# A change to a kernel

A Trainium2 kernel in raw Bass. Each change is traced through the code before it is run; then its result is given, and at the end why.

## The inputs

From the reference program:

~~~python
kernel_name = 'mk_adaln_ffn_d1_seqx_r8_1f7107'
~~~

The reference program's inputs, by name, type and shape:

~~~text
x: float32 [32, 32, 256]
itok_B_1_198: int32 [32]
L0_cond_weights: float32 [200, 32, 32]
L0_ffn_gate_w: float32 [256, 8]
L0_ffn_w1: float32 [8, 256, 1024]
L0_ffn_b1: float32 [8, 1024]
L0_ffn_w2: float32 [8, 1024, 256]
L0_ffn_b2: float32 [8, 256]
L0_ffn_wd: float32 [8, 256, 32]
L0_ffn_wu: float32 [8, 32, 256]
L0_ffn_sw1: float32 [256, 1024]
L0_ffn_sb1: float32 [1024]
L0_ffn_sw2: float32 [1024, 256]
L0_ffn_sb2: float32 [256]
L0_ffn_swd: float32 [256, 32]
L0_ffn_swu: float32 [32, 256]
~~~

## The kernel

This version passes the check below. Parts that the changes do not touch are left out, as marked.

~~~python
from contextlib import ExitStack
import concourse.bass as bass
from concourse import mybir
F32 = mybir.dt.float32
F32R = mybir.dt.float32r
BF16 = mybir.dt.bfloat16
I32 = mybir.dt.int32
U32 = mybir.dt.uint32
ALU = mybir.AluOpType
ACT = mybir.ActivationFunctionType
AX_X = mybir.AxisListType.X
P = 128
B, C, D = 32, 32, 256
T = B * C
NT = T // P
SPT = P // C
E, K = 8, 2
H = 4 * D
RANK = 32
CAP = int(T * 1.25 / E)
SLOTS = K * CAP
SHARED_SCALE = 0.2
KD = D // P
NF = H // P
HT = NF + 1
HALF = T // 2
HTILES = HALF // P
QUARTER = HALF // 2
QTILES = QUARTER // P
EARLY = HTILES + QTILES
LAST = E + 2
ROW = D + 4
VALUES = 3
ST = (SLOTS + P - 1) // P
ST_ROWS = [min(P, SLOTS - s * P) for s in range(ST)]
CHUNKS = 4
LATE_LO = 1
FC = H // CHUNKS
FT = NF // CHUNKS
FEW = 2 * P + P // 4
STEP = P // 8
COUNT_AT = 4
MAP_AT = 2
TOKENS_AFTER = (3, 4, 5, 6)
ROWS_FROM = E // 2
STEPS_AT = (2, 4)
SIZES = [FEW - STEP * sum(r >= s for s in STEPS_AT) for r in range(E)]
WARM_UP = 6
ON_DVE, ON_ACT, ON_POOL = ((1, 0), (1, 1), (0, 0)), ((0, 3), (0, 2), (1, 3)), ((0, 1), (1, 2))
OUT_OF_REACH = -1.0e30
PAST_END = float(1 << 20)
N_BIAS1, N_SBIAS1 = E * NF, NF
N_BIAS = N_BIAS1 + N_SBIAS1
LOW = 3 * RANK
LOW_GATE = LOW + 2 * E
def build(nc, x, itok, cond_w, gate_w, w1, b1, w2, b2, wd, wu, sw1, sb1, sw2, sb2, swd, swu, out, slot_rows, cond_rows):
    with ExitStack() as ctx:
        def sb(name, shape, dt=F32):
            return ctx.enter_context(nc.sbuf_tensor(name, shape, dt))
        def bank(name):
            return ctx.enter_context(nc.psum_tensor(name, [P, 512], F32))
        def sem(name):
            return ctx.enter_context(nc.semaphore(name))
        hid_ps = [bank(f"hid_ps{i}") for i in range(3)]
        y_ps = [bank(f"y_ps{i}") for i in range(2)]
        turn_ps = [bank(f"turn_ps{i}") for i in range(2)]
        row_ps = bank("row_ps")
        ident = sb("ident", [P, P])
        before = sb("before", [P, P], BF16)
# ... lines 70 to 108 left out
        at_place = sb("at_place", [P, NT, K, P], F32R)
# ... lines 110 to 113 left out
        slot_src = sb("slot_src", [P, E, ST], I32)
# ... lines 115 to 119 left out
        warm_act = sb("warm_act", [P, 1])
# ... lines 121 to 124 left out
        base = sb("base", [P, NT, D])
        xct_h = sb("xct_h", [P, KD, T], F32R)
        xct_l = sb("xct_l", [P, KD, T], F32R)
# ... lines 128 to 133 left out
        y_t = sb("y_t", [P, KD, SLOTS])
        y_flat = y_t[:, :, :].rearrange("p k n -> p (k n)")
        keyed = y_flat[:, 0:NT * K * E * ST].rearrange("p (t k e s) -> p t k e s", t=NT, k=K, e=E)
        y_row = sb("y_row", [P, ST, D])
        w1_raw = sb("w1_raw", [P, KD, H])
        wd_raw = sb("wd_raw", [P, KD, RANK])
# ... lines 140 to 145 left out
        w2_h = [sb(f"w2_h{i}", [P, NF, D], F32R) for i in range(2)]
        w2_l = [sb(f"w2_l{i}", [P, NF, D], F32R) for i in range(2)]
        wu_s = [sb(f"wu_s{i}", [P, D], F32R) for i in range(2)]
        gelu_f = sb("gelu_f", [P, 3, HALF])
        scores = token_row[0:2 * E, :, :].rearrange("p t f -> p (t f)")[:, 0:T]
        xct_f = base[:, :, :].rearrange("p t f -> p (t f)").rearrange("p (k n) -> p k n", k=KD)
        cond_t = gelu_f[0:C, :, :].rearrange("p r n -> p (r n)")[:, 0:C * B]
        hid_h = sb("hid_h", [P, NF, HALF], F32R)
        hid_l = sb("hid_l", [P, NF, HALF], F32R)
        low_s = sb("low_s", [P, HALF], F32R)
        itok_in = sem("itok_in")
        x_loaded = [sem(f"x_loaded{h}") for h in range(2)]
        gate_in = sem("gate_in")
        biases_in = sem("biases_in")
        w1_in = sem("w1_in")
        wd_in = sem("wd_in")
        w2_in = sem("w2_in")
# ... lines 163 to 165 left out
        slots_in = [sem(f"slots_in{i}") for i in range(2)]
# ... lines 167 to 169 left out
        combined = sem("combined")
# ... lines 171 to 186 left out
        low_ready = sem("low_ready")
# ... lines 188 to 206 left out
        map_made = sem("map_made")
        used_known = sem("used_known")
        w1_hi = sem("w1_hi")
        w1_lo = sem("w1_lo")
        wd_hi = sem("wd_hi")
        wd_lo = sem("wd_lo")
        w2_hi = sem("w2_hi")
        w2_lo = sem("w2_lo")
        wu_hi = sem("wu_hi")
        wu_lo = sem("wu_lo")
        hid_made = sem("hid_made")
        hid_gelu = sem("hid_gelu")
        hid_split = sem("hid_split")
        y_made = sem("y_made")
        base_done = sem("base_done")
        sums_back = sem("sums_back")
        y_copied = sem("y_copied")
        y_turned = sem("y_turned")
        y_weighted = sem("y_weighted")
        slots_turned = sem("slots_turned")
        slots_hi = sem("slots_hi")
        slots_lo = sem("slots_lo")
        side_math = sem("side_math")
        slots_sided = sem("slots_sided")
        x_v = x.rearrange("b c f -> (b c) f").rearrange("(t p) f -> p t f", p=P)
        out_v = out[0:T, :].rearrange("(t p) f -> p t f", p=P)
        spare_v = out[T:T + SLOTS, :].rearrange("(p j) f -> p j f", p=64)
        cond_v = cond_w.rearrange("s c d -> s (c d)")
        cond_dc = cond_g[:, :].rearrange("b (c d) -> b d c", c=C)
        diag_v = cond_t.rearrange("c (d t g) -> c g t d", d=C, g=SPT)
        sw1_v = sw1.rearrange("(k p) f -> p k f", p=P)
        swd_v = swd.rearrange("(k p) r -> p k r", p=P)
        sw2_v = sw2.rearrange("(t p) f -> p t f", p=P)
        x_rows = slot_rows.rearrange("a b -> (a b)")[0:T * D].rearrange("(t f) -> t f", f=D)
        x_rows_v = x_rows.rearrange("(t p) f -> p t f", p=P)
        w1_v = w1.rearrange("e (k p) f -> e p k f", p=P)
        w2_v = w2.rearrange("e (t p) f -> e p t f", p=P)
        wd_v = wd.rearrange("e (k p) r -> e p k r", p=P)
        def hid_count(u, j):
            return u * HT + (j + 1)
        def diag_part(half, g):
            d = slice(half * (C // 2), (half + 1) * (C // 2))
            return cond_diag[g * C:(g + 1) * C, :, g * C + d.start:g * C + d.stop], diag_v[:, g, :, d]
        def hid_before(v):
            return v * HT
        def wd_pair(v, par):
# ... lines 253 to 259 left out
        def hid_ring(u):
            return [hid_ps[2], y_ps[1], y_ps[0], hid_ps[0], hid_ps[1], turn_ps[1]] if u == 0 else hid_ps
        def hid_bank(u, j):
            return row_ps if u == 1 and j == 0 else hid_ring(u)[j % len(hid_ring(u))]
        token_bank = [hid_bank(0, j) for j in TOKENS_AFTER]
        rows_bank = [y_ps[0], y_ps[1], row_ps]
        rows_tiles = [ST - 1] + list(range(ST - 1))
        TURNED_AT = 2
        def y_before(v):
            return EARLY + sum(KD if e < ROWS_FROM else ST for e in range(v - 2))
        block = ctx.enter_context(nc.Block())
        @block.sync
        def _(sp):
            at_rank = {}
            def load_first(v):
                if v == 1:
                    sp.wait_ge(order_known, 1)
                if v <= E:
                    e = at_rank[v] = sp.value_load(order[0:1, v - 1:v], min_val=0, max_val=E - 1)
                sp.wait_ge(w1_lo, v * CHUNKS)
                sp.dma_start(w1_raw[:, :, :], w1_v[e] if v <= E else sw1_v).then_inc(w1_in, 16)
                sp.wait_ge(wd_lo, v)
                sp.dma_start(wd_raw[:, :, :], wd_v[e] if v <= E else swd_v).then_inc(wd_in, 16)
                sp.wait_ge(wu_lo, v)
                for g in range(3):
                    sp.dma_start(wu_raw[g * RANK:(g + 1) * RANK, :], wu[e] if v <= E else swu).then_inc(wu_in, 16)
                sp.dma_start(wu_raw[LOW:LOW + 2, :],
                             (b2[e] if v <= E else sb2).partition_broadcast(2)).then_inc(wu_in, 16)
            def load_second(v):
                sp.wait_ge(w2_lo, v * CHUNKS)
                sp.dma_start(w2_raw[:, :, :], w2_v[at_rank[v]] if v <= E else sw2_v).then_inc(w2_in, 16)
            sp.dma_start(itok_col[:, :], itok.rearrange("(b a) -> b a", a=1)).then_inc(itok_in, 16)
            sp.dma_start(x_in[:, 0:HTILES, :], x_v[:, 0:HTILES, :]).then_inc(x_loaded[0], 16)
            sp.dma_start(gate_raw[:, :, :], gate_w.rearrange("(k p) e -> p k e", p=P)).then_inc(gate_in, 16)
            sp.dma_start(wd_raw[:, :, :], swd_v).then_inc(wd_in, 16)
            sp.wait_ge(cond_in, 16)
            sp.dma_start(x_in[:, HTILES:NT, :], x_v[:, HTILES:NT, :]).then_inc(x_loaded[1], 16)
            sp.dma_start(w1_raw[:, :, 0:H // 2], sw1_v[:, :, 0:H // 2]).then_inc(w1_in, 16)
            sp.dma_start(w1_raw[:, :, H // 2:H], sw1_v[:, :, H // 2:H]).then_inc(w1b_in, 16)
            sp.dma_start(w2_raw[:, :, :], sw2_v).then_inc(w2_in, 16)
            for g in range(3):
                sp.dma_start(wu_raw[g * RANK:(g + 1) * RANK, :], swu).then_inc(wu_in, 16)
            sp.wait_ge(rows_zero, 1)
            sp.dma_start(wu_raw[LOW:LOW + 2, :], sb2.partition_broadcast(2)).then_inc(wu_in, 16)
            for h in range(2):
                sp.wait_ge(rows_copied, (h + 1) * NT // 4)
                half = slice(h * HTILES, (h + 1) * HTILES)
                sp.dma_start(x_rows_v[:, half, :], token_row[:, half, :]).then_inc(x_rows_out[h], 16)
            load_first(1)
            load_second(1)
            sp.wait_ge(empty_made, 1)
            sp.dma_start(spare_v, empty_row[0:64, :].unsqueeze(1).to_broadcast([64, SLOTS // 64, D])).then_inc(spare_out, 16)
            sp.wait_ge(x_loaded[1], 16)
            sp.dma_start(out_v[:, EARLY:NT, :], x_in[:, EARLY:NT, :]).then_inc(base_out, 16)
            sp.wait_ge(base_done, HTILES)
            sp.dma_start(out_v[:, 0:HTILES, :], base[:, 0:HTILES, :]).then_inc(base_out, 16)
            load_first(2)
            load_second(2)
            sp.wait_ge(base_done, EARLY)
            sp.dma_start(out_v[:, HTILES:EARLY, :], base[:, HTILES:EARLY, :]).then_inc(base_out, 16)
            for v in range(3, E + 2):
                load_first(v)
                load_second(v)
            sp.wait_ge(spare_out, 16)
            sp.wait_ge(combined, 16 * ST * E)
            sp.dma_start(base[:, EARLY:NT, :], out_v[:, EARLY:NT, :]).then_inc(sums_back, 16)
            for t in range(EARLY, NT):
                sp.wait_ge(base_done, t + 1)
                sp.dma_start(out_v[:, t:t + 1, :], base[:, t:t + 1, :]).then_inc(base_out, 16)
            sp.wait_ge(base_out, 16 * (3 + QTILES))
        @block.gpsimd
        def _(pool):
# ... lines 332 to 341 left out
            pool.iota(rank_of[:, :, :], pattern=[[0, NT], [-1, E]], base=E, channel_multiplier=0,
                      allow_small_or_imprecise_dtypes=True).then_inc(consts, 1)
            pool.wait_ge(consts, 2)
            pool.affine_select(out=before[:, :], in_=ones[:, :], compare_op=ALU.is_gt, fill=0.0, base=0,
# ... lines 346 to 356 left out
            pool.iota(row_of[:, :, :], pattern=[[1, E], [0, E]], base=0, channel_multiplier=0,
                      allow_small_or_imprecise_dtypes=True).then_inc(consts, 1)
            pool.iota(col_of[:, :, :], pattern=[[0, E], [1, E]], base=0, channel_multiplier=0,
                      allow_small_or_imprecise_dtypes=True).then_inc(consts, 1)
            def wd_hi_part(v, par):
                if v >= 2:
                    pool.wait_ge(hid_made, hid_before(v))
                pool.wait_ge(wd_in, 16 * (v + 1))
                pool.tensor_copy(wd_pair(v, par)[0], wd_raw[:, :, :].unsqueeze(2).to_broadcast(
                    [P, KD, 3, RANK])).then_inc(wd_hi, 1)
            def wu_hi_part(v, par):
                if v >= 2:
                    pool.wait_ge(y_made, y_before(v))
                pool.wait_ge(wu_in, 64 * (v + 1))
                pool.tensor_copy(wu_s[par][:, :], wu_raw[:, :]).then_inc(wu_hi, 1)
            def gather(e, par):
                if e >= 2:
                    pool.wait_ge(slots_turned, (e - 1) * KD)
                for s in range(ST):
                    n = ST_ROWS[s]
                    pool.indirect_dma_start(
                        out=slot_in[par][0:n, s, :], out_offset=None, in_=x_rows,
                        in_offset=bass.IndirectOffsetOnAxis(ap=slot_src[0:n, e, s:s + 1].bitcast(U32),
                                                            axis=0)).then_inc(slots_in[par], 16)
            def combine(e, par):
                pool.wait_ge(y_weighted, e * ST + 1)
                if e > 0:
                    pool.wait_ge(combined, e * (16 * ST))
                for i, s in enumerate(rows_tiles if e >= ROWS_FROM else range(ST)):
                    n = ST_ROWS[s]
                    if i > 0:
                        pool.wait_ge(y_weighted, e * ST + i + 1)
                    pool.indirect_dma_start(
                        out=out, out_offset=bass.IndirectOffsetOnAxis(ap=slot_tok[0:n, e, s:s + 1].bitcast(U32), axis=0),
                        in_=y_row[0:n, s, :], in_offset=None,
                        compute_op=ALU.add).then_inc(combined, 16)
            wd_hi_part(0, 0)
            pool.wait_ge(wd_hi, 1)
# ... lines 395 to 429 left out
                for i, s in enumerate(STEPS_AT):
                    ins = pool.tensor_scalar(steps_down[:, i, :], rank_at[:, :], float(s), float(STEP), ALU.is_ge, ALU.mult)
                ins.then_inc(rank_ready, 1)
            rank_experts()
            wd_hi_part(1, 1)
            wu_hi_part(1, 1)
            pool.wait_ge(slots_sided, 1)
            for h in range(2):
                pool.wait_ge(x_rows_out[h], 16)
            gather(0, 0)
            pool.wait_ge(slots_in[0], 16 * ST)
            gather(1, 1)
            def period(e, par):
                if e + 2 < E:
                    gather(e + 2, par)
                wd_hi_part(e + 2, par)
                wu_hi_part(e + 2, par)
                if e == 1:
                    pool.wait_ge(base_out, 48)
                    pool.wait_ge(spare_out, 16)
                if e > 0:
                    combine(e - 1, 1 - par)
# ... lines 452 to 455 left out
        def _(act):
# ... lines 457 to 459 left out
            def w1_chunk(v, par, c):
                if c == 0:
                    act.wait_ge(w1_in, 16 * (v + 1))
                act.activation(w1_h[par][:, :, c * FC:(c + 1) * FC], w1_raw[:, :, c * FC:(c + 1) * FC],
                               ACT.Copy).then_inc(w1_hi, 1)
            def w2_chunk(v, par, c):
                if c == 0:
                    act.wait_ge(w2_in, 16 * (v + 1))
                    if v >= 2:
                        act.wait_ge(y_made, y_before(v))
                act.activation(w2_h[par][:, c * FT:(c + 1) * FT, :], w2_raw[:, c * FT:(c + 1) * FT, :],
                               ACT.Copy).then_inc(w2_hi, 1)
# ... lines 472 to 486 left out
            def copy_rows(b):
                act.wait_ge(rows_made, b + 1)
                act.activation(token_row[:, 2 * b:2 * b + 2, :],
                               token_bank[b][:, :].rearrange("p (t f) -> p t f", t=2), ACT.Copy).then_inc(rows_copied, 1)
# ... lines 491 to 500 left out
            def gelu_tile(u, j, n, bias):
                act.wait_ge(hid_made, made_count(u, j))
                if u == 1 and j == 0:
                    act.wait_ge(y_made, HTILES)
                if u == 0 and j < 3:
                    pass
                else:
                    act.wait_ge(hid_split, hid_count(u, j) - 3)
                src = hid_bank(u, j)
                if j == 0:
                    act.activation(gelu_f[2 * RANK:3 * RANK, 0, 0:n], src[2 * RANK:3 * RANK, 0:n], ACT.Gelu)
                    act.activation(low_s[0:LOW, 0:n], src[0:LOW, 0:n], ACT.Gelu).then_inc(hid_gelu, 1)
                else:
                    act.activation(gelu_f[:, j % 3, 0:n], src[:, 0:n], ACT.Gelu, bias=bias(j - 1))
                    act.activation(hid_h[:, j - 1, 0:n], src[:, 0:n], ACT.Gelu, bias=bias(j - 1)).then_inc(hid_gelu, 1)
            def slots_hi_part():
                for k in range(KD):
                    act.activation(xs_h[:, k, :], turn_ps[k][:, 0:SLOTS], ACT.Copy).then_inc(slots_hi, 1)
            shared_bias = lambda f: bias_t[:, N_BIAS1 + f:N_BIAS1 + f + 1]
            for j in range(HT):
# ... lines 521 to 528 left out
                    act.activation(used_raw[:, :, :], turn_ps[0][:, NT * K * E:(NT + 1) * K * E].rearrange(
                        "p (k e) -> p k e", k=K), ACT.Copy).then_inc(used_copied, 1)
            for b in range(NT // 2):
                copy_rows(b)
            act.wait_ge(centred, 1)
            act.activation(expd[:, :, :], expd[:, :, :], ACT.Exp).then_inc(expd_made, 1)
            for j in range(HT):
                gelu_tile(1, j, QUARTER, shared_bias)
            for c in range(CHUNKS):
                w1_chunk(1, 1, c)
            for c in range(CHUNKS):
                w2_chunk(1, 1, c)
                if c == 0:
                    act.wait_ge(slots_turned, KD)
                    slots_hi_part()
            act.wait_ge(bias_sorted, 1)
            def period(e, par):
                for j in range(HT):
                    gelu_tile(e + 2, j, SLOTS, lambda f: bias_s[:, e, f:f + 1])
                for c in range(CHUNKS):
                    w1_chunk(e + 2, par, c)
                    if c == 1 and e < E - 1:
                        act.wait_ge(slots_turned, e * KD + 2 * KD)
                        slots_hi_part()
                for c in range(CHUNKS):
                    w2_chunk(e + 2, par, c)
                for m in range(KD if e < ROWS_FROM else 0):
                    act.wait_ge(y_made, y_before(e + 2) + (m + 1))
                    act.activation(y_t[:, m, :], y_ps[m][:, 0:SLOTS], ACT.Copy).then_inc(y_copied, 1)
            for e in range(E):
                period(e, e % 2)
            for j in range(HT):
                gelu_tile(LAST, j, QUARTER, shared_bias)
        @block.vector
        def _(dve):
            dve.memset(warm_act[:, :], 0.0).then_inc(warm_set, 1)
            dve.memset(wu_raw[LOW:P, :], 0.0).then_inc(rows_zero, 1)
            dve.memset(cond_diag[:, :, :], 0.0).then_inc(diag_zero, 1)
            dve.memset(less_high[:, :], 0.0)
            dve.memset(low_s[LOW:P, :].bitcast(F32), 0.0).then_inc(low_ready, 1)
            dve.wait_ge(low_ready, 1)
            dve.memset(less_high[RANK:2 * RANK, :], -1.0)
            dve.memset(less_high[LOW:LOW + 1, :], -1.0)
            dve.memset(low_s[LOW:LOW + 2, :].bitcast(F32), 1.0).then_inc(low_ready, 1)
            def w1_chunk(c, par, v):
                dve.wait_ge(w1_hi, v * CHUNKS + c + 1)
                cols = slice(c * FC, (c + 1) * FC)
                dve.tensor_tensor(w1_l[par][:, :, cols], w1_raw[:, :, cols], w1_h[par][:, :, cols].bitcast(F32),
                                  ALU.subtract).then_inc(w1_lo, 1)
            def w2_chunk(c, par, v):
                dve.wait_ge(w2_hi, v * CHUNKS + c + 1)
                rows = slice(c * FT, (c + 1) * FT)
                dve.tensor_tensor(w2_l[par][:, rows, :], w2_raw[:, rows, :], w2_h[par][:, rows, :].bitcast(F32),
                                  ALU.subtract).then_inc(w2_lo, 1)
            def wd_part(par, v):
                dve.wait_ge(wd_hi, v + 1)
                hi, lo = wd_pair(v, par)
                dve.tensor_tensor(lo, wd_raw[:, :, :].unsqueeze(2).to_broadcast([P, KD, 3, RANK]), hi.bitcast(F32),
                                  ALU.subtract).then_inc(wd_lo, 1)
            def wu_part(par, v):
                dve.wait_ge(wu_hi, v + 1)
                dve.wait_ge(low_ready, 2)
                dve.scalar_tensor_tensor(out=wu_s[par][:, :], in0=wu_s[par][:, :].bitcast(F32), scalar=less_high[:, 0:1],
                                         in1=wu_raw[:, :], op0=ALU.mult, op1=ALU.add).then_inc(wu_lo, 1)
            def split_tile(u, j, n):
                dve.wait_ge(hid_gelu, hid_count(u, j))
                if j == 0:
                    lo = slice(2 * RANK, 3 * RANK)
                    dve.tensor_tensor(low_s[lo, 0:n], gelu_f[lo, 0, 0:n], low_s[lo, 0:n].bitcast(F32),
                                      ALU.subtract).then_inc(hid_split, 1)
                else:
                    dve.tensor_tensor(hid_l[:, j - 1, 0:n], gelu_f[:, j % 3, 0:n], hid_h[:, j - 1, 0:n].bitcast(F32),
                                      ALU.subtract).then_inc(hid_split, 1)
# ... lines 602 to 621 left out
            def copy_scores(h):
                dve.wait_ge(hid_made, made_count(h, 0))
                dve.tensor_copy(scores[:, h * HALF:(h + 1) * HALF], hid_bank(h, 0)[LOW:LOW_GATE, :]).then_inc(scores_copied, 1)
# ... lines 625 to 632 left out
            def step(ins):
                steps[0] += 1
                ins.then_inc(route, 1)
                dve.wait_ge(route, steps[0])
            def over_e(ap):
                return ap.unsqueeze(2).to_broadcast([P, NT, E])
# ... lines 639 to 653 left out
            def centre():
                dve.tensor_tensor(expd[:, :, 0:E], logits[:, :, :], over_e(top[0][:, :]), ALU.subtract)
                dve.tensor_tensor(expd[:, :, E], top[1][:, :], top[0][:, :], ALU.subtract).then_inc(centred, 1)
# ... lines 657 to 699 left out
            def value_tokens():
# ... lines 701 to 704 left out
                                      values[:, :, k, :].unsqueeze(3).to_broadcast([P, NT, VALUES, E * ST]),
                                      ALU.mult).then_inc(keyed_made, 1)
                step(dve.tensor_tensor(used_by[:, :], used[:, 0, :], used[:, 1, :], ALU.add))
                for i in range(len(STEPS_AT)):
                    step(dve.tensor_tensor(used_by[:, :], used_by[:, :], steps_down[:, i, :], ALU.add))
                dve.tensor_reduce(most_used[:, :], used_by[:, :], AX_X, ALU.max).then_inc(used_known, 1)
            def sort_biases():
                picks = y_t[:, :, :].rearrange("p k n -> p (k n)")[:, 0:E * NF * E].rearrange("p (r f e) -> p r f e", r=E, f=NF)
                dve.tensor_tensor(picks, bias_t[:, 0:N_BIAS1].rearrange("p (e f) -> p f e", e=E).unsqueeze(1).to_broadcast(
                    [P, E, NF, E]), has_rank[:, :, :].unsqueeze(2).to_broadcast([P, E, NF, E]), ALU.mult).then_inc(bias_picked, 1)
                dve.wait_ge(bias_picked, 1)
                dve.tensor_reduce(bias_s[:, :, :], picks, AX_X, ALU.add).then_inc(bias_sorted, 1)
            def side_data():
                dve.wait_ge(map_made, 1)
                turned = turn_ps[1][:, 0:VALUES * E * ST].rearrange("p (v e s) -> p v e s", v=VALUES, e=E)
                token = turned[:, 0, :, :]
                dve.tensor_scalar(slot_src[:, :, :], token, -1.0, 0.0, ALU.add, ALU.max)
                dve.tensor_scalar(slot_free[:, :, :], token, 0.0, None, ALU.is_equal).then_inc(side_math, 1)
                dve.tensor_copy(slot_w[:, :, :], turned[:, 1, :, :]).then_inc(side_math, 1)
                dve.wait_ge(side_math, 2)
                dve.tensor_tensor(slot_row[:, :, :], slot_free[:, :, :], spare_row[:, :, :], ALU.mult).then_inc(side_math, 1)
                dve.tensor_tensor(slot_w[:, :, :], slot_w[:, :, :], turned[:, 2, :, :], ALU.add)
                dve.wait_ge(side_math, 3)
                dve.scalar_tensor_tensor(out=slot_tok[:, :, :], in0=token, scalar=-1.0, in1=slot_row[:, :, :],
                                         op0=ALU.add, op1=ALU.add).then_inc(slots_sided, 1)
            def shared_row(t):
                dve.wait_ge(y_made, t + 1)
                dve.scalar_tensor_tensor(out=base[:, t, :], in0=y_ps[t % 2][:, 0:D], scalar=SHARED_SCALE,
                                         in1=x_in[:, t, :], op0=ALU.mult, op1=ALU.add).then_inc(base_done, 1)
            def slots_lo_part(e):
                for k in range(KD):
                    dve.wait_ge(slots_hi, e * KD + (k + 1))
                    dve.tensor_tensor(xs_l[:, k, :], turn_ps[k][:, 0:SLOTS], xs_h[:, k, :].bitcast(F32),
                                      ALU.subtract).then_inc(slots_lo, 1)
            def weigh_rows(e, par):
                if e > 0:
                    dve.wait_ge(combined, e * (16 * ST))
                dve.wait_ge(slots_sided, 1)
                for s in range(ST):
                    n = ST_ROWS[s]
                    dve.wait_ge(y_turned, e * ST + (1 if s == 0 else ST))
                    src = y_ps[0][0:n, 0:D] if s == 0 else row_ps[0:n, (s - 1) * D:s * D]
                    dve.tensor_scalar(y_row[0:n, s, :], src, slot_w[0:n, e, s:s + 1], None,
                                      ALU.mult).then_inc(y_weighted, 1)
            def weigh_made(e):
                dve.wait_ge(combined, e * (16 * ST))
                dve.wait_ge(slots_sided, 1)
                for i, s in enumerate(rows_tiles):
                    n = ST_ROWS[s]
                    dve.wait_ge(y_made, y_before(e + 2) + (i + 1))
                    dve.tensor_scalar(y_row[0:n, s, :], rows_bank[s][0:n, 0:D], slot_w[0:n, e, s:s + 1], None,
                                      ALU.mult).then_inc(y_weighted, 1)
            choose(0)
            choose(1)
# ... lines 759 to 785 left out
                split_tile(1, j, QUARTER)
                if j == MAP_AT:
                    side_data()
                if j == MAP_AT + 2:
                    wd_part(1, 1)
                    wu_part(1, 1)
            for c in range(CHUNKS):
                w1_chunk(c, 1, 1)
            w2_chunk(0, 1, 1)
            shared_row(HTILES)
            slots_lo_part(0)
            sort_biases()
            shared_row(HTILES + 1)
            w2_chunk(1, 1, 1)
            w2_chunk(2, 1, 1)
            w2_chunk(3, 1, 1)
            def period(e, par, rows=True):
                for j in range(HT):
                    split_tile(e + 2, j, SLOTS)
                    if rows and j == 3:
                        if e - 1 < ROWS_FROM:
                            weigh_rows(e - 1, 1 - par)
                        else:
                            weigh_made(e - 1)
                    if rows and 2 <= j < LATE_LO + 2:
                        w2_chunk(CHUNKS - LATE_LO - 2 + j, 1 - par, e + 1)
                for c in range(CHUNKS):
                    w1_chunk(c, par, e + 2)
                    if c == 1:
                        wd_part(par, e + 2)
                        wu_part(par, e + 2)
                        if e < E - 1:
                            slots_lo_part(e + 1)
                for c in range(CHUNKS - LATE_LO):
                    w2_chunk(c, par, e + 2)
            period(0, 0, rows=False)
            for e in range(1, E):
                period(e, e % 2)
            def last_row(t):
                dve.wait_ge(y_made, y_before(LAST) + (t - EARLY + 1))
                dve.wait_ge(sums_back, 16)
                dve.scalar_tensor_tensor(out=base[:, t, :], in0=y_ps[t % 2][:, 0:D], scalar=SHARED_SCALE,
                                         in1=base[:, t, :], op0=ALU.mult, op1=ALU.add).then_inc(base_done, 1)
            weigh_made(E - 1)
            for j in range(HT):
                split_tile(LAST, j, QUARTER)
                if j == 2:
                    w2_chunk(CHUNKS - 1, 1, E + 1)
            for t in range(EARLY, NT):
                last_row(t)
        @block.tensor
        def _(pe):
            def three(out_ap, l_h, l_l, r_h, r_l, start, stop):
                pe.matmul(out_ap, l_h, r_h, start=start, stop=False)
                pe.matmul(out_ap, l_h, r_l, start=False, stop=False)
                return pe.matmul(out_ap, l_l, r_h, start=False, stop=stop)
# ... lines 842 to 846 left out
            pe.wait_ge(biases_in, 32)
            pe.transpose(row_ps[:, 0:N_BIAS], bias_rows[0:N_BIAS, :], ident[0:N_BIAS, 0:N_BIAS]).then_inc(bias_turned, 1)
            for h in range(2):
                pe.wait_ge(diag_dve, len(ON_DVE))
# ... lines 851 to 885 left out
            def hidden(u, j, par, v, x_h, x_l, cols, n):
                if j > 0 and (j - 1) % FT == 0:
                    pe.wait_ge(w1_lo, v * CHUNKS + ((j - 1) // FT + 1))
                if j == 0:
                    pe.wait_ge(wd_lo, v + 1)
                if u < 2 and j == 0:
                    pe.wait_ge(gate_lo, 1)
                    pe.wait_ge(xct_lo, (u + 1) * KD)
                elif u > 0 or j >= len(hid_ring(0)):
                    pe.wait_ge(hid_gelu, hid_count(u, j) - len(hid_ring(u)))
                m = P if j > 0 else LOW if u > 1 else LOW_GATE
                dst = hid_bank(u, j)[0:m, 0:n]
                for k in range(KD):
                    if j == 0 and u < 2:
                        l_h, l_l = low_gate_h[:, k, :], low_gate_l[:, k, :]
                    elif j == 0:
                        l_h, l_l = (w[:, k, :, :].rearrange("p g r -> p (g r)") for w in (wd_h[par], wd_l[par]))
                    else:
                        l_h, l_l = (w[:, k, (j - 1) * P:j * P] for w in (w1_h[par], w1_l[par]))
                    ins = three(dst, l_h, l_l, x_h[:, k, cols], x_l[:, k, cols], k == 0, k == KD - 1)
                ins.then_inc(hid_made, 1)
            def shared_out(h, t):
                n = h * HTILES + t
                if t == 0:
                    pe.wait_ge(wu_lo, 1)
                    pe.wait_ge(hid_split, h * HT + 1)
                if n >= 2:
                    pe.wait_ge(base_done, n - 1)
                elif n == 0:
                    pe.wait_ge(hid_gelu, hid_count(0, HT - 1))
                dst = y_ps[n % 2][:, 0:D]
                cols = slice(t * P, (t + 1) * P)
                pe.matmul(dst, low_s[:, cols], wu_s[0][:, :], start=True, stop=False)
                for f in range(NF):
                    if n == 0 and f % FT == 0:
                        pe.wait_ge(w2_lo, f // FT + 1)
                    if t == 0:
                        pe.wait_ge(hid_split, h * HT + (f + 2))
                    ins = three(dst, hid_h[:, f, cols], hid_l[:, f, cols], w2_h[0][:, f, :], w2_l[0][:, f, :],
                                False, f == NF - 1)
                ins.then_inc(y_made, 1)
            def expert_out(e, m, par, size):
                v = e + 1
                if m == 0:
                    pe.wait_ge(w2_lo, v * CHUNKS + CHUNKS)
                    pe.wait_ge(wu_lo, v + 1)
                    if e == 0:
                        pe.wait_ge(base_done, EARLY)
                    else:
                        pe.wait_ge(y_weighted, e * ST)
                dst = y_ps[m][:, 0:size]
                cols = slice(m * P, (m + 1) * P)
                pe.wait_ge(hid_split, hid_count(e + 2, 0))
                pe.matmul(dst, wu_s[par][:, cols], low_s[:, 0:size], start=True, stop=False)
                for f in range(NF):
                    if m == 0:
                        pe.wait_ge(hid_split, hid_count(e + 2, f + 1))
                    ins = three(dst, w2_h[par][:, f, cols], w2_l[par][:, f, cols], hid_h[:, f, 0:size],
                                hid_l[:, f, 0:size], False, f == NF - 1)
                ins.then_inc(y_made, 1)
            def rows_out(e, par, size):
                v = e + 1
                pe.wait_ge(w2_lo, v * CHUNKS + CHUNKS)
                pe.wait_ge(wu_lo, v + 1)
                pe.wait_ge(y_weighted, e * ST)
                pe.wait_ge(hid_split, hid_count(e + 2, 0))
                tiles = [s for s in rows_tiles if size > s * P]
                if ST - 1 not in tiles:
                    pe.matmul(rows_bank[ST - 1][0:ST_ROWS[ST - 1], 0:D], low_s[:, (ST - 1) * P:SLOTS], wu_s[par][:, :],
                              start=True, stop=True).then_inc(y_made, 1)
                for s in tiles:
                    n = min(P, size - s * P)
                    dst = rows_bank[s][0:n, 0:D]
                    cols = slice(s * P, s * P + n)
                    pe.matmul(dst, low_s[:, cols], wu_s[par][:, :], start=True, stop=False)
                    for f in range(NF):
                        if s == tiles[0]:
                            pe.wait_ge(hid_split, hid_count(e + 2, f + 1))
                        ins = three(dst, hid_h[:, f, cols], hid_l[:, f, cols], w2_h[par][:, f, :], w2_l[par][:, f, :],
                                    False, f == NF - 1)
                    ins.then_inc(y_made, 1)
            def turn_slots(e, par, tiles):
                pe.wait_ge(slots_in[par], (e // 2 + 1) * 16 * ST)
                if e == 0:
                    pe.wait_ge(consts, 11)
                    pe.wait_ge(slots_sided, 1)
                else:
                    pe.wait_ge(slots_lo, e * KD)
                for k in range(KD):
                    for s in range(tiles):
                        ins = pe.transpose(turn_ps[k][:, s * P:(s + 1) * P], slot_in[par][:, s, k * P:(k + 1) * P],
                                           ident[:, :])
                    ins.then_inc(slots_turned, 1)
            def turn_results(e):
                pe.wait_ge(y_copied, e * KD + 1)
                if e > 0:
                    pe.wait_ge(y_weighted, e * ST)
                for m in range(KD):
                    if m > 0:
# ... lines 985 to 1020 left out
                    for b in range(NT // 2):
                        make_rows(b)
                for t in range(HTILES if h == 0 else QTILES):
                    shared_out(h, t)
                    if h == 1 and t == 0:
                        turn_slots(0, 0, ST)
            def experts(sizes):
                for e, size in enumerate(sizes):
                    other = (e + 1) % 2
                    pe.wait_ge(slots_lo, (e + 1) * KD)
                    for j in range(HT):
                        hidden(e + 2, j, other, e + 1, xs_h, xs_l, slice(0, size), size)
                        if 0 < e <= ROWS_FROM and j == TURNED_AT:
                            turn_results(e - 1)
                    if e < E - 1:
                        turn_slots(e + 1, other, (sizes[e + 1] + P - 1) // P)
                    if e < ROWS_FROM:
                        for m in range(KD):
                            expert_out(e, m, other, size)
                    else:
                        rows_out(e, other, size)
            pe.wait_ge(used_known, 1)
            most = pe.value_load(most_used[0:1, 0:1], min_val=0, max_val=SLOTS)
            with pe.If(most <= FEW):
                experts(SIZES)
            with pe.Else():
                experts([SLOTS] * E)
            for j in range(HT):
                hidden(LAST, j, 1, E + 1, xct_h, xct_l, slice(HALF + QUARTER, T), QUARTER)
            pe.wait_ge(w2_lo, (E + 2) * CHUNKS)
            pe.wait_ge(wu_lo, E + 2)
            pe.wait_ge(y_weighted, E * ST)
            pe.wait_ge(hid_split, hid_count(LAST, 0))
            for t in range(QTILES):
                dst = y_ps[(EARLY + t) % 2][:, 0:D]
                cols = slice(t * P, (t + 1) * P)
                pe.matmul(dst, low_s[:, cols], wu_s[1][:, :], start=True, stop=False)
                for f in range(NF):
                    if t == 0:
                        pe.wait_ge(hid_split, hid_count(LAST, f + 1))
                    ins = three(dst, hid_h[:, f, cols], hid_l[:, f, cols], w2_h[1][:, f, :], w2_l[1][:, f, :],
                                False, f == NF - 1)
                ins.then_inc(y_made, 1)
_INS = ["x", "itok_B_1_198", "L0_cond_weights", "L0_ffn_gate_w", "L0_ffn_w1", "L0_ffn_b1", "L0_ffn_w2", "L0_ffn_b2",
        "L0_ffn_wd", "L0_ffn_wu", "L0_ffn_sw1", "L0_ffn_sb1", "L0_ffn_sw2", "L0_ffn_sb2", "L0_ffn_swd", "L0_ffn_swu"]
def kernel(**inputs):
    import numpy as np
    import concourse.bacc as bacc
    from concourse.bass_utils import run_bass_kernel_spmd
    nc = bacc.Bacc("TRN2", target_bir_lowering=False, num_devices=1)
    arrays, args = {}, []
    for name in _INS:
        a = np.ascontiguousarray(inputs[name])
        arrays[f"in_{name}"] = a
        args.append(nc.dram_tensor(f"in_{name}", a.shape, mybir.dt.from_np(a.dtype), kind="ExternalInput").ap())
    out = nc.dram_tensor("out_rows", (T + SLOTS, D), F32, kind="ExternalOutput").ap()
    slot_rows = nc.dram_tensor("slot_rows", (E * SLOTS, ROW), F32, kind="Internal").ap()
    cond_rows = nc.dram_tensor("cond_rows", (B, C * C), F32, kind="Internal").ap()
    build(nc, *args, out, slot_rows, cond_rows)
    r = run_bass_kernel_spmd(nc, [arrays], core_ids=[0])
    return r.results[0]["out_rows"][0:T].reshape(B, C, D)
~~~

## The check

Each version is built for the chip and then run in the instruction-level simulator with its race detector on. The run must end, and the outputs must be finite and agree with the reference within bounds. A version can fail by a data race, a semaphore race, a deadlock, NaN or inf, wrong values, a read of memory that it has not written, or a refusal by the build. The simulator fills memory that was never written with NaN and refuses most reads of bytes that still belong to an earlier tile.

## Change 1, to the kernel above

~~~diff
--- before.py
+++ after.py
@@ -33,6 +33,9 @@
 VALUES = 3
 ST = (SLOTS + P - 1) // P
 ST_ROWS = [min(P, SLOTS - s * P) for s in range(ST)]
+LEAST = K * T // E
+TILES = [ST] * (E - 1) + [LEAST // P]
+SCATTERS = sum(TILES)
 CHUNKS = 4
 LATE_LO = 1
 FC = H // CHUNKS
@@ -46,7 +49,7 @@
 STEPS_AT = (2, 4)
 SIZES = [FEW - STEP * sum(r >= s for s in STEPS_AT) for r in range(E)]
 WARM_UP = 6
-ON_DVE, ON_ACT, ON_POOL = ((1, 0), (1, 1), (0, 0)), ((0, 3), (0, 2), (1, 3)), ((0, 1), (1, 2))
+ON_DVE, ON_ACT, ON_POOL = ((1, 0), (1, 1)), ((0, 3), (0, 2), (1, 3)), ((0, 1), (0, 0), (1, 2))
 OUT_OF_REACH = -1.0e30
 PAST_END = float(1 << 20)
 N_BIAS1, N_SBIAS1 = E * NF, NF
@@ -153,6 +156,7 @@
         hid_h = sb("hid_h", [P, NF, HALF], F32R)
         hid_l = sb("hid_l", [P, NF, HALF], F32R)
         low_s = sb("low_s", [P, HALF], F32R)
+        low_last = at_place[:, 0, :, :].rearrange("p k c -> p (k c)")
         itok_in = sem("itok_in")
         x_loaded = [sem(f"x_loaded{h}") for h in range(2)]
         gate_in = sem("gate_in")
@@ -217,6 +221,8 @@
         hid_made = sem("hid_made")
         hid_gelu = sem("hid_gelu")
         hid_split = sem("hid_split")
+        low_last_gelu = sem("low_last_gelu")
+        low_last_made = sem("low_last_made")
         y_made = sem("y_made")
         base_done = sem("base_done")
         sums_back = sem("sums_back")
@@ -227,6 +233,7 @@
         slots_hi = sem("slots_hi")
         slots_lo = sem("slots_lo")
         side_math = sem("side_math")
+        sources_known = sem("sources_known")
         slots_sided = sem("slots_sided")
         x_v = x.rearrange("b c f -> (b c) f").rearrange("(t p) f -> p t f", p=P)
         out_v = out[0:T, :].rearrange("(t p) f -> p t f", p=P)
@@ -243,7 +250,7 @@
         w2_v = w2.rearrange("e (t p) f -> e p t f", p=P)
         wd_v = wd.rearrange("e (k p) r -> e p k r", p=P)
         def hid_count(u, j):
-            return u * HT + (j + 1)
+            return u * HT + (j + 1) - (1 if u == LAST else 0)
         def diag_part(half, g):
             d = slice(half * (C // 2), (half + 1) * (C // 2))
             return cond_diag[g * C:(g + 1) * C, :, g * C + d.start:g * C + d.stop], diag_v[:, g, :, d]
@@ -263,10 +270,11 @@
             return row_ps if u == 1 and j == 0 else hid_ring(u)[j % len(hid_ring(u))]
         token_bank = [hid_bank(0, j) for j in TOKENS_AFTER]
         rows_bank = [y_ps[0], y_ps[1], row_ps]
-        rows_tiles = [ST - 1] + list(range(ST - 1))
+        def rows_tiles(e):
+            return [ST - 1] * (TILES[e] == ST) + list(range(ST - 1))
         TURNED_AT = 2
         def y_before(v):
-            return EARLY + sum(KD if e < ROWS_FROM else ST for e in range(v - 2))
+            return EARLY + sum(KD if e < ROWS_FROM else TILES[e] for e in range(v - 2))
         block = ctx.enter_context(nc.Block())
         @block.sync
         def _(sp):
@@ -276,15 +284,16 @@
                     sp.wait_ge(order_known, 1)
                 if v <= E:
                     e = at_rank[v] = sp.value_load(order[0:1, v - 1:v], min_val=0, max_val=E - 1)
-                sp.wait_ge(w1_lo, v * CHUNKS)
-                sp.dma_start(w1_raw[:, :, :], w1_v[e] if v <= E else sw1_v).then_inc(w1_in, 16)
-                sp.wait_ge(wd_lo, v)
-                sp.dma_start(wd_raw[:, :, :], wd_v[e] if v <= E else swd_v).then_inc(wd_in, 16)
+                if v <= E:
+                    sp.wait_ge(wd_lo, v)
+                    sp.dma_start(wd_raw[:, :, :], wd_v[e]).then_inc(wd_in, 16)
                 sp.wait_ge(wu_lo, v)
                 for g in range(3):
                     sp.dma_start(wu_raw[g * RANK:(g + 1) * RANK, :], wu[e] if v <= E else swu).then_inc(wu_in, 16)
                 sp.dma_start(wu_raw[LOW:LOW + 2, :],
                              (b2[e] if v <= E else sb2).partition_broadcast(2)).then_inc(wu_in, 16)
+                sp.wait_ge(w1_lo, v * CHUNKS)
+                sp.dma_start(w1_raw[:, :, :], w1_v[e] if v <= E else sw1_v).then_inc(w1_in, 16)
             def load_second(v):
                 sp.wait_ge(w2_lo, v * CHUNKS)
                 sp.dma_start(w2_raw[:, :, :], w2_v[at_rank[v]] if v <= E else sw2_v).then_inc(w2_in, 16)
@@ -321,7 +330,7 @@
                 load_first(v)
                 load_second(v)
             sp.wait_ge(spare_out, 16)
-            sp.wait_ge(combined, 16 * ST * E)
+            sp.wait_ge(combined, 16 * SCATTERS)
             sp.dma_start(base[:, EARLY:NT, :], out_v[:, EARLY:NT, :]).then_inc(sums_back, 16)
             for t in range(EARLY, NT):
                 sp.wait_ge(base_done, t + 1)
@@ -372,7 +381,7 @@
             def gather(e, par):
                 if e >= 2:
                     pool.wait_ge(slots_turned, (e - 1) * KD)
-                for s in range(ST):
+                for s in range(TILES[e]):
                     n = ST_ROWS[s]
                     pool.indirect_dma_start(
                         out=slot_in[par][0:n, s, :], out_offset=None, in_=x_rows,
@@ -382,7 +391,7 @@
                 pool.wait_ge(y_weighted, e * ST + 1)
                 if e > 0:
                     pool.wait_ge(combined, e * (16 * ST))
-                for i, s in enumerate(rows_tiles if e >= ROWS_FROM else range(ST)):
+                for i, s in enumerate(rows_tiles(e) if e >= ROWS_FROM else range(ST)):
                     n = ST_ROWS[s]
                     if i > 0:
                         pool.wait_ge(y_weighted, e * ST + i + 1)
@@ -433,7 +442,7 @@
             rank_experts()
             wd_hi_part(1, 1)
             wu_hi_part(1, 1)
-            pool.wait_ge(slots_sided, 1)
+            pool.wait_ge(sources_known, 1)
             for h in range(2):
                 pool.wait_ge(x_rows_out[h], 16)
             gather(0, 0)
@@ -442,7 +451,8 @@
             def period(e, par):
                 if e + 2 < E:
                     gather(e + 2, par)
-                wd_hi_part(e + 2, par)
+                if e + 2 <= E:
+                    wd_hi_part(e + 2, par)
                 wu_hi_part(e + 2, par)
                 if e == 1:
                     pool.wait_ge(base_out, 48)
@@ -532,6 +542,7 @@
                 copy_rows(b)
             act.wait_ge(centred, 1)
             act.activation(expd[:, :, :], expd[:, :, :], ACT.Exp).then_inc(expd_made, 1)
+            act.activation(warm_act[:, :], warm_act[:, :], ACT.Gelu)
             for j in range(HT):
                 gelu_tile(1, j, QUARTER, shared_bias)
             for c in range(CHUNKS):
@@ -541,6 +552,10 @@
                 if c == 0:
                     act.wait_ge(slots_turned, KD)
                     slots_hi_part()
+            last_cols = slice(QUARTER, 2 * QUARTER)
+            act.wait_ge(map_made, 1)
+            act.activation(base[2 * RANK:LOW, NT - 1, :], row_ps[2 * RANK:LOW, last_cols], ACT.Gelu)
+            act.activation(low_last[0:LOW, :], row_ps[0:LOW, last_cols], ACT.Gelu).then_inc(low_last_gelu, 1)
             act.wait_ge(bias_sorted, 1)
             def period(e, par):
                 for j in range(HT):
@@ -557,7 +572,7 @@
                     act.activation(y_t[:, m, :], y_ps[m][:, 0:SLOTS], ACT.Copy).then_inc(y_copied, 1)
             for e in range(E):
                 period(e, e % 2)
-            for j in range(HT):
+            for j in range(1, HT):
                 gelu_tile(LAST, j, QUARTER, shared_bias)
         @block.vector
         def _(dve):
@@ -708,17 +723,18 @@
                 for i in range(len(STEPS_AT)):
                     step(dve.tensor_tensor(used_by[:, :], used_by[:, :], steps_down[:, i, :], ALU.add))
                 dve.tensor_reduce(most_used[:, :], used_by[:, :], AX_X, ALU.max).then_inc(used_known, 1)
-            def sort_biases():
-                picks = y_t[:, :, :].rearrange("p k n -> p (k n)")[:, 0:E * NF * E].rearrange("p (r f e) -> p r f e", r=E, f=NF)
+            picks = y_flat[:, 0:E * NF * E].rearrange("p (r f e) -> p r f e", r=E, f=NF)
+            def pick_biases():
                 dve.tensor_tensor(picks, bias_t[:, 0:N_BIAS1].rearrange("p (e f) -> p f e", e=E).unsqueeze(1).to_broadcast(
                     [P, E, NF, E]), has_rank[:, :, :].unsqueeze(2).to_broadcast([P, E, NF, E]), ALU.mult).then_inc(bias_picked, 1)
+            def sort_biases():
                 dve.wait_ge(bias_picked, 1)
                 dve.tensor_reduce(bias_s[:, :, :], picks, AX_X, ALU.add).then_inc(bias_sorted, 1)
             def side_data():
                 dve.wait_ge(map_made, 1)
                 turned = turn_ps[1][:, 0:VALUES * E * ST].rearrange("p (v e s) -> p v e s", v=VALUES, e=E)
                 token = turned[:, 0, :, :]
-                dve.tensor_scalar(slot_src[:, :, :], token, -1.0, 0.0, ALU.add, ALU.max)
+                dve.tensor_scalar(slot_src[:, :, :], token, -1.0, 0.0, ALU.add, ALU.max).then_inc(sources_known, 1)
                 dve.tensor_scalar(slot_free[:, :, :], token, 0.0, None, ALU.is_equal).then_inc(side_math, 1)
                 dve.tensor_copy(slot_w[:, :, :], turned[:, 1, :, :]).then_inc(side_math, 1)
                 dve.wait_ge(side_math, 2)
@@ -749,7 +765,7 @@
             def weigh_made(e):
                 dve.wait_ge(combined, e * (16 * ST))
                 dve.wait_ge(slots_sided, 1)
-                for i, s in enumerate(rows_tiles):
+                for i, s in enumerate(rows_tiles(e)):
                     n = ST_ROWS[s]
                     dve.wait_ge(y_made, y_before(e + 2) + (i + 1))
                     dve.tensor_scalar(y_row[0:n, s, :], rows_bank[s][0:n, 0:D], slot_w[0:n, e, s:s + 1], None,
@@ -789,16 +805,28 @@
                 if j == MAP_AT + 2:
                     wd_part(1, 1)
                     wu_part(1, 1)
+                if j == MAP_AT + 3:
+                    pick_biases()
+                if j == MAP_AT + 5:
+                    sort_biases()
             for c in range(CHUNKS):
                 w1_chunk(c, 1, 1)
             w2_chunk(0, 1, 1)
             shared_row(HTILES)
             slots_lo_part(0)
-            sort_biases()
             shared_row(HTILES + 1)
             w2_chunk(1, 1, 1)
             w2_chunk(2, 1, 1)
             w2_chunk(3, 1, 1)
+            def low_of_last():
+                dve.wait_ge(low_last_gelu, 1)
+                lo = slice(2 * RANK, LOW)
+                dve.tensor_tensor(low_last[lo, :], base[lo, NT - 1, :], low_last[lo, :].bitcast(F32),
+                                  ALU.subtract).then_inc(low_last_made, 1)
+                dve.memset(low_last[LOW:P, :].bitcast(F32), 0.0).then_inc(low_ready, 1)
+                dve.wait_ge(low_ready, 3)
+                dve.memset(low_last[LOW:LOW + 2, :].bitcast(F32), 1.0).then_inc(low_last_made, 1)
+            low_of_last()
             def period(e, par, rows=True):
                 for j in range(HT):
                     split_tile(e + 2, j, SLOTS)
@@ -812,7 +840,8 @@
                 for c in range(CHUNKS):
                     w1_chunk(c, par, e + 2)
                     if c == 1:
-                        wd_part(par, e + 2)
+                        if e + 2 <= E:
+                            wd_part(par, e + 2)
                         wu_part(par, e + 2)
                         if e < E - 1:
                             slots_lo_part(e + 1)
@@ -827,7 +856,7 @@
                 dve.scalar_tensor_tensor(out=base[:, t, :], in0=y_ps[t % 2][:, 0:D], scalar=SHARED_SCALE,
                                          in1=base[:, t, :], op0=ALU.mult, op1=ALU.add).then_inc(base_done, 1)
             weigh_made(E - 1)
-            for j in range(HT):
+            for j in range(1, HT):
                 split_tile(LAST, j, QUARTER)
                 if j == 2:
                     w2_chunk(CHUNKS - 1, 1, E + 1)
@@ -949,8 +978,8 @@
                 pe.wait_ge(wu_lo, v + 1)
                 pe.wait_ge(y_weighted, e * ST)
                 pe.wait_ge(hid_split, hid_count(e + 2, 0))
-                tiles = [s for s in rows_tiles if size > s * P]
-                if ST - 1 not in tiles:
+                tiles = [s for s in rows_tiles(e) if size > s * P]
+                if TILES[e] == ST and ST - 1 not in tiles:
                     pe.matmul(rows_bank[ST - 1][0:ST_ROWS[ST - 1], 0:D], low_s[:, (ST - 1) * P:SLOTS], wu_s[par][:, :],
                               start=True, stop=True).then_inc(y_made, 1)
                 for s in tiles:
@@ -965,7 +994,7 @@
                                     False, f == NF - 1)
                     ins.then_inc(y_made, 1)
             def turn_slots(e, par, tiles):
-                pe.wait_ge(slots_in[par], (e // 2 + 1) * 16 * ST)
+                pe.wait_ge(slots_in[par], 16 * sum(TILES[par:e + 1:2]))
                 if e == 0:
                     pe.wait_ge(consts, 11)
                     pe.wait_ge(slots_sided, 1)
@@ -1024,6 +1053,23 @@
                     shared_out(h, t)
                     if h == 1 and t == 0:
                         turn_slots(0, 0, ST)
+            def last_quarter():
+                for j in range(1, HT):
+                    hidden(LAST, j, 1, E + 1, xct_h, xct_l, slice(HALF + QUARTER, T), QUARTER)
+                pe.wait_ge(w2_lo, (E + 2) * CHUNKS)
+                pe.wait_ge(wu_lo, E + 2)
+                pe.wait_ge(y_weighted, SCATTERS)
+                pe.wait_ge(low_last_made, 2)
+                for t in range(QTILES):
+                    dst = y_ps[(EARLY + t) % 2][:, 0:D]
+                    cols = slice(t * P, (t + 1) * P)
+                    pe.matmul(dst, low_last[:, cols], wu_s[1][:, :], start=True, stop=False)
+                    for f in range(NF):
+                        if t == 0:
+                            pe.wait_ge(hid_split, hid_count(LAST, f + 1))
+                        ins = three(dst, hid_h[:, f, cols], hid_l[:, f, cols], w2_h[1][:, f, :], w2_l[1][:, f, :],
+                                    False, f == NF - 1)
+                    ins.then_inc(y_made, 1)
             def experts(sizes):
                 for e, size in enumerate(sizes):
                     other = (e + 1) % 2
@@ -1039,28 +1085,13 @@
                             expert_out(e, m, other, size)
                     else:
                         rows_out(e, other, size)
+                last_quarter()
             pe.wait_ge(used_known, 1)
             most = pe.value_load(most_used[0:1, 0:1], min_val=0, max_val=SLOTS)
             with pe.If(most <= FEW):
                 experts(SIZES)
             with pe.Else():
-                experts([SLOTS] * E)
-            for j in range(HT):
-                hidden(LAST, j, 1, E + 1, xct_h, xct_l, slice(HALF + QUARTER, T), QUARTER)
-            pe.wait_ge(w2_lo, (E + 2) * CHUNKS)
-            pe.wait_ge(wu_lo, E + 2)
-            pe.wait_ge(y_weighted, E * ST)
-            pe.wait_ge(hid_split, hid_count(LAST, 0))
-            for t in range(QTILES):
-                dst = y_ps[(EARLY + t) % 2][:, 0:D]
-                cols = slice(t * P, (t + 1) * P)
-                pe.matmul(dst, low_s[:, cols], wu_s[1][:, :], start=True, stop=False)
-                for f in range(NF):
-                    if t == 0:
-                        pe.wait_ge(hid_split, hid_count(LAST, f + 1))
-                    ins = three(dst, hid_h[:, f, cols], hid_l[:, f, cols], w2_h[1][:, f, :], w2_l[1][:, f, :],
-                                False, f == NF - 1)
-                ins.then_inc(y_made, 1)
+                experts([SLOTS] * (E - 1) + [LEAST])
 _INS = ["x", "itok_B_1_198", "L0_cond_weights", "L0_ffn_gate_w", "L0_ffn_w1", "L0_ffn_b1", "L0_ffn_w2", "L0_ffn_b2",
         "L0_ffn_wd", "L0_ffn_wu", "L0_ffn_sw1", "L0_ffn_sb1", "L0_ffn_sw2", "L0_ffn_sb2", "L0_ffn_swd", "L0_ffn_swu"]
 def kernel(**inputs):
~~~

### Trace

1. The hunks in order:
   - Constants: `LEAST`=2·1024/8=256, `TILES`=[3]·7+[2], `SCATTERS`=23.
   - Diagonal part (0,0) moves from `ON_DVE` to `ON_POOL`.
   - `low_last` views `at_place[:, 0]`. New semaphores are `low_last_gelu`, `low_last_made` and `sources_known`.
   - `hid_count` drops by one for u=10. `rows_tiles` becomes a function of e, and `y_before` sums `TILES`.
   - Sync: `load_first` loads wd, wu, then w1, with no wd for v=9. The final `combined` wait becomes 16·23.
   - Pool: gather and combine follow `TILES`. The first gather waits `sources_known`. `wd_hi_part(9)` goes.
   - Scalar: a Gelu on `warm_act`, a Gelu of `row_ps` columns 256:512 into `base` tile 7 and `low_last`, and LAST starts at j=1.
   - Vector: biases are picked and sorted earlier, `low_of_last` is added, `wd_part(9)` goes, and LAST starts at j=1.
   - Tensor: `last_quarter` sits inside both branches, and expert 7 has two tiles.

2. Sizes. SLOTS=320, ST=3, HT=9, EARLY=6, LAST=10. `SIZES` is 288,288,272,272,256,256,256,256. The last rank has the smallest use, and the mean over eight experts is at most 2048/8=256, so its use is at most 256. Sizes of 256 were already used for ranks 4 to 7 when `most <= FEW`. The unseen `rank_experts` fixes the descending order that those sizes also need. In the Else branch 256 is therefore enough for rank 7.

3. Can a removed third tile leave a wait too high? `rows_out(7)` has tiles [0,1] and increments `y_made` twice. `y_before(9)`=6+8+9=23 and `y_before(10)`=25. `weigh_made(7)` waits 24 and 25, and `last_row` waits 26 and 27. `y_weighted` ends at 21+2=23, which is what `pe.wait_ge(y_weighted, SCATTERS)` asks. `combine(7)` waits 22 then 23, and `combined` reaches 336+32=368=16·23. The counts meet.

4. Gather 7 makes two transfers. `16 * sum(TILES[par:e+1:2])` with par=1, e=7 is 16·(3+3+3+2)=176, exactly what is posted; for e=6 it is 16·12=192. `turn_slots(7)` reads (256+127)//128=2 tiles in either branch. `slots_hi_part` still copies columns 256:320 of `turn_ps`, which hold finite values from earlier experts and feed no matmul of size 256.

5. Does skipping tile (10,0) break the ring of three? `hid_count(10,1)`=91 and the wait in `hidden` is 88. Bank `hid_ps[1]` was last read for (9,7), count 89, so that wait alone is one short. Before it, however, `rows_out(7)` waits `hid_split` up to `hid_count(9,8)`=90, which follows all Gelus of u=9. Tile (10,4) reuses the bank of (10,1), whose count is 91, and waits 90+5-1-3=91. Last trip: j=8 waits 95, the count of (10,5). The ring holds.

6. The same shortfall on `gelu_f`: (10,1) writes slot 1, last read by split (9,7), and waits `hid_split` only to 88. The tile's `hid_made` comes from a PE instruction issued after the wait for 90, so waiting for that tile closes the gap. From j=4 on the counts are exact. `made_count` is left out; built on `hid_count`, it gives 91 to 98, matching the total of `hid_made`. A private formula cannot be ruled out.

7. Does `row_ps` hold the last quarter's low product? `copy_scores(1)` reads all 512 columns of `hid_bank(1, 0)`, so tile (1,0) covers tokens 512 to 1023; columns 256:512 are tokens 768 to 1023. No bias enters at j=0. The next printed writer is `turn_results(0)`, inside e=1, after `pe.wait_ge(slots_lo, 4)`. DVE makes that increment in `period(0)`, after `low_of_last` waited `low_last_gelu`. That orders the Scalar reads before the write and keeps the bank free of another engine meanwhile. Unseen helpers between the tiles are not printed.

8. Are the bytes of `low_last` free? Scalar waits `map_made`, when the token placing matmuls are done; `map_slots` is left out, and `side_data` already treats that semaphore as the end of the map. The view is [128, 256] in F32R. Rows 0:96 come from Gelu; rows 64:96 become the residue by `base - low_last`, both inputs starting at partition 64. Rows 96:128 are zeroed, `low_ready` reaches 3 and is waited for, then rows 96:98 become 1.0. All 128 contraction rows are written. `low_last_made` gets two ordered DVE increments, and PE waits for 2.

9. Temporary `base[64:96, 7, :]` is `xct_f` k=1, tokens 768 to 1023. Scalar writes the temporary only after waiting `map_made`. Shared rows write tiles 4 and 5 only. The `sums_back` load overwrites tile 7 after all scatters, which follow `low_of_last` on the DVE chain.

10. Sync order. `load_first(v)` now needs `wu_lo` v before w1 of v is fetched. For v=3, `wu_part(·,2)` sits in DVE `period(0)` after w1 chunks 0 and 1 of v=2, already loaded; Pool's `wu_hi_part(2)` needs `y_made` 6. Neither needs w1 of v=3. For v=9, `wu_lo` 9 comes from `period(6)`. No cycle. wd now ends at v=8, and with j=0 gone from LAST nobody waits `wd_lo` 10. For v=1 the placement of part 0 is unseen, but all three waits also preceded `load_second(1)` before.

11. `sources_known` rides on the instruction that writes `slot_src`, the only index `gather` reads. `slot_tok` is read by `combine` after `y_weighted`, which DVE issues after `slots_sided`. PE still waits `slots_sided` before reusing `turn_ps`.

12. Biases: `picks` covers y_flat 0:512, over `keyed` 0:384. It is now written at j=5, after `side_data` at j=2 waited `map_made`. The DVE value products and PE map reads precede that. `has_rank` comes from unseen ranking; `steps_down`, at the end of `rank_experts`, is used earlier by `value_tokens`. Scalar writes `y_t` only after `bias_sorted`.

13. `warm_act` is reread by Scalar in place. The initial memset signals `warm_set`, and any earlier Scalar write lies behind many round trips such as `w1_hi` to `hid_made`. The Gelu of a finite value stays finite and feeds nothing.

14. Diagonal part (0,0) uses partitions 0:32 on both sides, in SBUF, legal for Pool. PE waits `len(ON_DVE)`, now 2. Pool's wait per half is left out. Half-0 entries still precede the half-1 entry, which suits a per-half count, but a fixed h+1 count would be short. That stays unproven.

15. Weighing up: no printed line shows a fault. The riskiest new access is the late read of `row_ps` columns 256:512, closed by the chain `low_last_gelu` to `slots_lo` to `turn_results(0)`. The residual risks are the unseen `made_count`, Pool's diagonal wait and hidden users of `row_ps`. The forecast is a pass.

Verdict before the run: it passes the check (chance of passing: 79 in 100).

### Result

The version passed the check. It also gave the right result on a Trainium2 chip.

## Why change 1 passed

A near version failed with a data race:

~~~text
RaceCondition: Single-core race (core 0)
WRITE(gelu_f) without proper synchronization with prior op READ(gelu_f) which is DVE instruction #120, but this WRITE is only synchronized with DVE instructions through #115.
Prior Instruction I-1468 : DVE TensorTensor wait:S[low_last_gelu]>=1 out=[dt.float32r@at_place_set+131072:[[2048, 32], [1, 256]]] in=[dt.float32@gelu_f_set+98560:[[1536, 32], [1, 256]], dt.float32@at_place_set+131072:[[2048, 32], [1, 256]]] op=AluOpType.subtract  update:S[low_last_made]++1
[cut]
~~~

From that version to this one:

~~~diff
--- before.py
+++ after.py
@@ -555,5 +555,5 @@
             last_cols = slice(QUARTER, 2 * QUARTER)
             act.wait_ge(map_made, 1)
-            act.activation(gelu_f[2 * RANK:3 * RANK, 0, last_cols], row_ps[2 * RANK:LOW, last_cols], ACT.Gelu)
+            act.activation(base[2 * RANK:LOW, NT - 1, :], row_ps[2 * RANK:LOW, last_cols], ACT.Gelu)
             act.activation(low_last[0:LOW, :], row_ps[0:LOW, last_cols], ACT.Gelu).then_inc(low_last_gelu, 1)
             act.wait_ge(bias_sorted, 1)
@@ -822,5 +822,5 @@
                 dve.wait_ge(low_last_gelu, 1)
                 lo = slice(2 * RANK, LOW)
-                dve.tensor_tensor(low_last[lo, :], gelu_f[lo, 0, QUARTER:2 * QUARTER], low_last[lo, :].bitcast(F32),
+                dve.tensor_tensor(low_last[lo, :], base[lo, NT - 1, :], low_last[lo, :].bitcast(F32),
                                   ALU.subtract).then_inc(low_last_made, 1)
                 dve.memset(low_last[LOW:P, :].bitcast(F32), 0.0).then_inc(low_ready, 1)
~~~

The place most easily broken is the full-precision Gelu that Scalar parks for `low_of_last`. The near version put it in `gelu_f[2 * RANK:3 * RANK, 0, last_cols]`, columns 256:512 of slot 0. Scalar then enters `period(0)`, where `gelu_tile(2, 0, SLOTS, ...)` writes columns 0:320 of those partitions.

That tile waits `hid_split` for 19-3=16 and `hid_made`. PE's tile behind `hid_made` waited `slots_lo` for 2. Both come from DVE before `low_of_last`. After `slots_lo_part(0)` DVE issues one `shared_row`, three `w2_chunk` calls, then the subtract, the fifth. This fits "DVE instruction #120" against "through #115". The message names the read, I-1468. The write is cut off, so this tile is the likely one.

This version uses `base[2 * RANK:LOW, NT - 1, :]`. Its next printed writer is the load that increments `sums_back`, behind `sp.wait_ge(combined, 16 * SCATTERS)`. The scatters wait `y_weighted`, which DVE increments only after `low_of_last`. PE reads `low_last` after `pe.wait_ge(low_last_made, 2)`.

The deciding rule, shown by code and message: when another engine's compute instruction reads a scratch range last, its next writer must wait, directly or through a chain of waits, on that read or on a later compute instruction or drain of that engine.

The trace in hindsight. The forecast was right. Step 9 decided it, following the `base` temporary to the `sums_back` load. Step 15 ranked `row_ps` as the riskiest access, while the near run broke on the temporary.

Step 9 is false in "Shared rows write tiles 4 and 5 only": with `EARLY`=6, `base` tiles 0 to 5 are shared rows. Tile 7 stays untouched either way.

Steps 2, 6 to 8, 10, 12 and 14 touched left-out lines, among them `rank_experts`, `made_count`, `map_slots`, the ranking and Pool's diagonal wait. The pass settles `made_count` and that diagonal wait for the tested inputs.

To carry over. When an intermediate is parked in unused columns of a rotating buffer, compare the widest later write to that slot with the parked columns, and check that its waits lie after the parked value's last read.
